# A change to a kernel

A Trainium2 kernel in raw Bass. Each change is traced through the code before it is run; then its result is given, and at the end why.

## The inputs

The reference program's inputs, by name, type and shape:

~~~text
x: float32 [16, 112, 256]
ctx_1024: float32 [16, 375, 256]
mask_Bx1xSxS2_if1: int32 [16, 1, 112, 375]
L0_attn_Wq: float32 [256, 256]
L0_attn_bq: float32 [256]
L0_attn_Wk: float32 [256, 256]
L0_attn_bk: float32 [256]
L0_attn_Wv: float32 [256, 256]
L0_attn_bv: float32 [256]
L0_attn_Wo: float32 [256, 256]
L0_xattn_Wq: float32 [256, 256]
L0_xattn_bq: float32 [256]
L0_xattn_Wk: float32 [256, 256]
L0_xattn_bk: float32 [256]
L0_xattn_Wv: float32 [256, 256]
L0_xattn_bv: float32 [256]
L0_xattn_Wo: float32 [256, 256]
L0_xattn_bo: float32 [256]
L0_ffn_gate_w: float32 [1024, 256]
L0_ffn_up_w: float32 [1024, 256]
L0_ffn_down_w: float32 [256, 1024]
L0_ffn_s_in: float32 [1]
L0_ffn_s_in_down: float32 [1]
~~~

## The kernel

This version passes the check below. Parts that the changes do not touch are left out, as marked.

~~~python
from contextlib import ExitStack
import concourse.bass as bass
from concourse import mybir
FP32, BF16, I32 = mybir.dt.float32, mybir.dt.bfloat16, mybir.dt.int32
RMAX = bass.bass_isa.ReduceOp.max
ALU, ACT, AX = mybir.AluOpType, mybir.ActivationFunctionType, mybir.AxisListType
# ... lines 7 to 12 stand in the diff
NE = D // P
HM = H // NE
NPAIR = H // 2
BLK = 16
NT = B * TOK // P
NEG_SELF = -1.0e9
PEN = -(2.0 ** 100)
EPS = 1e-5
HALF = TOK // 2
SCALE = DH ** -0.5
# ... lines 23 to 32 left out
class Links(Count):
    def __init__(self, eng, sem):
        super().__init__()
        self.eng, self.sem = eng, sem
    def __call__(self, ins):
        self.n += 1
        ins.then_inc(self.sem, 1)
        self.eng.wait_ge(self.sem, self.value())
def wait(eng, sem, value):
    if isinstance(value, int) and value <= 0:
        return
    eng.wait_ge(sem, value)
def staged(step, depth):
    for turn in range(B + depth - 1):
        step(lambda s: (turn - s, (turn - s) % 2, (turn - s) // 2) if 0 <= turn - s < B else None)
def feed_forward(nc, stack, xsx, varp, minus_half, q_w, identb, alpha, gs, out):
    scope = ExitStack()
    def sb(name, shape, dt=FP32):
        return scope.enter_context(nc.sbuf_tensor(name, shape, dt))
# ... lines 52 to 96 left out
    def halves(k):
# ... lines 98 to 103 left out
        return sum(len(halves(j)) for j in range(k))
# ... lines 105 to 113 left out
    with nc.Block() as block:
        @block.sync
        def _(sp):
            sp.wait_ge(s["nmr"], 1)
            for b, row, tile, off, n in pieces():
                sp.dma_start(xt[off:off + n, tile, :], xsx[row:row + n, b, :]).then_inc(x_in[tile // 2], 16)
            rows = out.rearrange("b t d -> (b t) d").rearrange("(n p) d -> p n d", p=P)
            for p in range(NPT):
                sp.wait_ge(s["y"], p + 1)
                sp.dma_start(rows[:, 2 * p:2 * p + 2, :], ores[:, p % 2]).then_inc(stored[p % 2], 16)
            for r in range(2):
                sp.wait_ge(stored[r], 16 * ((NPT + 1 - r) // 2))
        @block.vector
        def _(dve):
            link = Links(dve, s["link"])
            dve.tensor_scalar(varp[:], xsx[:, :, D + 1], EPS, None, ALU.add).then_inc(s["var"], 1)
# ... lines 130 to 135 left out
            dve.scalar_tensor_tensor(out=xsx[:, :, D], in0=xsx[:, :, D], scalar=-1.0, in1=xsx[:, :, D + 1],
                                     op0=ALU.mult, op1=ALU.mult).then_inc(s["nmr"], 1)
# ... lines 138 to 161 left out
            def hidden(p, a):
# ... lines 163 to 165 left out
                dve.scalar_tensor_tensor(
                    out=unit[:, p % 2, a * FF:(a + 1) * FF].rearrange("p (c f) -> p c f", c=2), in0=up_ps[:],
                    scalar=neg_alpha[:, 1:2], in1=silu[:, a].rearrange("p (c f) -> p c f", c=2),
                    op0=ALU.mult, op1=ALU.mult).then_inc(s["hidden"], 1)
# ... lines 170 to 197 left out
        def _(pool):
            pool.wait_ge(s["var"], 1)
            pool.tensor_tensor(xsx[:, :, D + 1], varp[:], minus_half[:], ALU.pow).then_inc(s["pow"], 1)
            def product(k, c, done):
                bs = in_blocks(c)
                pool.tensor_tensor(blocks(qv[:, k % 2, c]), blocks(r16[:, c]), spread(sc8[:, k % 2, bs], bs.stop - bs.start),
                                   ALU.mult).then_inc(done, 1)
            for k in range(TURNS + 1):
# ... lines 206 to 213 left out
                if k < TURNS:
                    pool.wait_ge(s["inv"], k + 1)
                    for c in halves(k):
                        bs = in_blocks(c)
                        pool.tensor_tensor(blocks(unit_t[:, c]), blocks(unit[:, k % 2, c]),
                                           spread(inv[:, bs], bs.stop - bs.start), ALU.mult).then_inc(s["t"], 1)
        @block.scalar
        def _(act):
# ... lines 222 to 225 left out
            def normal(k):
                act.wait_ge(x_in[k], 16 * sum(tile // 2 == k for _, _, tile, _, _ in pieces()))
                wait(act, s["t"], first_half(k - 1))
                for a in range(2):
                    tile = 2 * k + a
                    act.activation(unit[:, k % 2, HC + a * D:HC + (a + 1) * D], xt[:, tile, 0:D], ACT.Identity,
                                   bias=xt[:, tile, D:D + 1], scale=xt[:, tile, D + 1:D + 2]).then_inc(s["norm"], 1)
            def magnitude(k, n):
                c = halves(k)[n]
                act.wait_ge(s["t"], first_half(k) + n + 1)
                act.activation(mag[:, c], unit_t[:, c], ACT.Abs, scale=FP4_SHIFT).then_inc(s["mag"], 1)
            def gated(p, a):
# ... lines 238 to 240 left out
                act.activation(silu[:, a].rearrange("p (c f) -> p c f", c=2), gate_ps[:], ACT.Silu,
                               scale=neg_alpha[:, 0:1]).then_inc(s["silu"], 1)
# ... lines 243 to 322 left out
def decoder_layer(nc, x, ctx_in, mask, a_wq, a_bq, a_wk, a_bk, a_wv, a_bv, a_wo,
                  c_wq, c_bq, c_wk, c_bk, c_wv, c_bv, c_wo, c_bo,
                  w_gate, w_up, w_down, s_in, s_in_down, out):
    with ExitStack() as stack:
        attention = ExitStack()
        def sb(name, shape, dt=FP32):
            return attention.enter_context(nc.sbuf_tensor(name, shape, dt))
        def keep(name, shape, dt=FP32):
            return stack.enter_context(nc.sbuf_tensor(name, shape, dt))
        def sem(name):
            return stack.enter_context(nc.semaphore(name))
        xsx = keep("xsx", [TOK, B, D + 2])
        xs, mv = xsx[:, :, 0:D], xsx[:, :, D:D + 2]
        identb = keep("identb", [P, P], BF16)
# ... lines 337 to 339 left out
        varp = keep("varp", [TOK, B])
        minus_half = keep("minus_half", [TOK, B])
        all_stats = sb("all_stats", [TOK, B, 6])
        stats = all_stats[:, 0:2]
        resid = sb("resid", [TOK, 2, D])
        mvt = sb("mvt", [TOK, 2, 2])
# ... lines 346 to 351 stand in the diff
        cq, ck, cv, cwo = (sb(n, [P, NE, D]) for n in ("cq", "ck", "cv", "cwo"))
        abq, abk, cbq, cbk = (sb(n, [P, NE]) for n in ("abq", "abk", "cbq", "cbk"))
        abv = sb("abv", [TOK, D])
        cbv = sb("cbv", [KP, D])
        cbo = sb("cbo", [TOK, D])
        xn = sb("xn", [TOK, 2, D])
        xnT = sb("xnT", [P, 2, NE, TOK])
        qz = sb("qz", [P, 2, NE, HM, TOK])
        qT = sb("qT", [P, 2, NE, TOK])
# ... lines 361 to 366 stand in the diff
        den = sb("den", [P, 3, TOK])
# ... lines 368 to 376 stand in the diff
        wide = attention.enter_context(nc.psum_tensor("wide", [P, 2, 512], FP32))
        WB = 3 * 2 * FF // BLK // B
        raw_w = sb("raw_w", [P, 3, 2 * FF])
        wmax = sb("wmax", [P, 3])
        gmax = sb("gmax", [P, 3])
        glob = sb("glob", [P, 5])
# ... lines 383 to 392 left out
        def two_heads(ap):
            return ap.rearrange("p (n s d) -> p n s d", s=2, d=DH)
        def pair_output(h):
            c, j = h // 2 // 4, h // 2 % 4
            return head_out[32 * j:32 * j + 32, c * TOK:(c + 1) * TOK]
        def pair_values(rows, r, kc, h):
            return v[0:rows, r, kc, h // 2, h % 2:h % 2 + 2, :].rearrange("p s d -> p (s d)")
        def blocks(ap):
            return ap.rearrange("p (n s) -> p n s", s=BLK)
        def over_blocks(ap, rows, n):
            return ap.unsqueeze(2).to_broadcast([rows, n, BLK])
        def block_scales(dve, link, src, bufs, g0, g1, meanwhile=None):
            amax, sc, e, sc8, inv = bufs
            link(dve.tensor_reduce(amax, src, AX.X, ALU.max, apply_absolute_value=True))
# ... lines 407 to 424 left out
        ld_x, ld_w, ld_c, ld_f = sem("ld_x"), sem("ld_w"), sem("ld_c"), sem("ld_f")
        w_max, w_gmax = sem("w_max"), sem("w_gmax")
        made, pad0 = sem("made"), sem("pad0")
        w_ps, w_sb = sem("w_ps"), sem("w_sb")
        stats_done, rstd_done = sem("stats_done"), sem("rstd_done")
        dve_link, pool_link = sem("dve_link"), sem("pool_link")
        banks = [buf[:, a] for buf in scores for a in range(2)]
        with nc.Block() as block:
            @block.sync
            def _(sp):
                sp.dma_start(xs, x.rearrange("b t d -> t b d")).then_inc(ld_x, 16)
                for n, w in enumerate((a_wq, a_wk, a_wv, a_wo)):
                    sp.dma_start(raw[:, n], w.rearrange("(a p) e -> p a e", p=P)).then_inc(ld_w, 16)
                for dst, w in ((cq, c_wq), (ck, c_wk), (cv, c_wv), (cwo, c_wo)):
                    sp.dma_start(dst[:], w.rearrange("(a p) e -> p a e", p=P)).then_inc(ld_c, 16)
                with nc.allow_non_contiguous_dma(reason="biases, one value per partition"):
                    for dst, bias in ((abq, a_bq), (abk, a_bk), (cbq, c_bq), (cbk, c_bk)):
                        sp.dma_start(dst[:], bias.rearrange("(a p) -> p a", p=P)).then_inc(ld_c, 16)
                for dst, bias, rows in ((abv, a_bv, TOK), (cbv, c_bv, KP), (cbo, c_bo, TOK)):
                    sp.dma_start(dst[:], bias.unsqueeze(0).to_broadcast([rows, D])).then_inc(ld_c, 16)
                for n, s in enumerate((s_in, s_in_down)):
                    sp.dma_start(gs[:, n:n + 1], s.unsqueeze(0).to_broadcast([P, 1])).then_inc(ld_c, 16)
                for n, w in enumerate((w_gate, w_up)):
                    sp.dma_start(raw_w[:, n].rearrange("p (n e) -> p n e", e=D),
                                 w.rearrange("(n p) e -> p n e", p=P)).then_inc(ld_f, 16)
                sp.dma_start(raw_w[:, 2].rearrange("p (n e) -> p n e", e=FF),
                             w_down.rearrange("(n p) e -> p n e", p=P)).then_inc(ld_f, 16)
            n_const = 4 + 4 + 3 + 2
            @block.gpsimd
            def _(pool):
                pool.memset(identf[:], 0.0).then_inc(pad0, 1)
# ... lines 456 to 462 stand in the diff
                pool.affine_select(out=own[:], in_=own[:], compare_op=ALU.is_ge, fill=0.0, base=0,
                                   pattern=[[-DH, HM]], channel_multiplier=1).then_inc(pool_link, 1)
                pool.affine_select(out=corners[:], in_=corners[:], compare_op=ALU.not_equal, fill=NEG_SELF,
                                   base=TOK - 1, pattern=[[0, 4], [-1, TOK]],
                                   channel_multiplier=1).then_inc(pool_link, 1)
                pool.wait_ge(pool_link, 2)
                pool.affine_select(out=own[:], in_=own[:], compare_op=ALU.is_ge, fill=0.0, base=DH - 1,
                                   pattern=[[DH, HM]], channel_multiplier=-1).then_inc(made, 1)
# ... lines 471 to 476 stand in the diff
            def _(pe):
                pe.wait_ge(made, 2)
                pe.wait_ge(ld_w, 64)
                for n, bank in enumerate(banks):
                    for c in range(NE):
# ... lines 482 to 491 left out
            def _(dve):
# ... lines 493 to 497 left out
                for b in range(B):
                    last = dve.bn_stats(all_stats[:, b], xs[:, b, :])
                link(last)
                for b in range(B):
                    last = dve.bn_aggr(mv[:, b, :], all_stats[:, b])
                link(last)
                dve.tensor_scalar(varp[:], mv[:, :, 1], EPS, None, ALU.add).then_inc(stats_done, 1)
        s = {n: sem("a_" + n) for n in (
            "xn", "xnT_ps", "small_read", "qk_ps", "qT", "qz", "v_ps", "s_ps", "max", "sm_ps", "exp",
            "rden", "prob", "pT_ps", "pT", "pv", "oT", "y_ps", "y_read", "link_d", "w_scale", "w_t")}
        wblk = [x[:, 0:WB] for x in blk]
        def weight_maxima(dve):
            dve.wait_ge(ld_f, 48)
            for n in range(3):
                dve.tensor_reduce(wmax[:, n:n + 1], raw_w[:, n], AX.X, ALU.max,
                                  apply_absolute_value=True).then_inc(w_max, 1)
        def global_scales(dve, link):
# ... lines 515 to 517 left out
            link(dve.tensor_scalar(glob[:, 0:3], glob[:, 0:3], FP8_MAX * FP4_MAX, None, ALU.mult))
            dve.tensor_scalar(alpha[:, 2:3], glob[:, 2:3], gs[:, 1:2], None, ALU.mult)
            link(dve.tensor_scalar(alpha[:, 0:2], glob[:, 0:2], gs[:, 0:1], None, ALU.mult))
            dve.reciprocal(alpha[:], alpha[:])
            for k, bit in enumerate((1.0, 1.0 + 2.0 ** -23)):
                for n in range(3):
                    dve.tensor_scalar(g_w[:, k, n], ones[:], glob[:, n:n + 1], bit, ALU.mult, ALU.mult)
                dve.tensor_scalar(g_x[:, k, 0:HB], ones[0:TOK, 0:HB], gs[0:TOK, 1:2], bit, ALU.mult, ALU.mult)
                dve.tensor_scalar(g_x[:, k, HB:], ones[0:TOK, 0:XB], gs[0:TOK, 0:1], bit, ALU.mult, ALU.mult)
        w_part = raw_w[:].rearrange("p w f -> p (w f)").rearrange("p (b f) -> p b f", b=B)
        q_part = q_w[:].rearrange("p w f -> p (w f)").rearrange("p (b f) -> p b f", b=B)
        g_part = g_w[:].rearrange("p k w n -> p k (w n)").rearrange("p k (b n) -> p k b n", b=B)
        in_ctx, in_mask = [sem(f"in_ctx{r}") for r in range(2)], [sem(f"in_mask{r}") for r in range(2)]
# ... lines 531 to 537 stand in the diff
                for b in range(2):
                    load_context(sp, b, b)
                    load_mask(sp, b, b)
            @block.vector
            def _(dve):
                link = Links(dve, s["link_d"])
                dve.wait_ge(rstd_done, 1)
                def half_max(q, u):
                    b, r, _ = q
                    wait(dve, s["s_ps"], 2 * b + u + 1)
                    dve.tensor_reduce(negmax[0:TOK, u, 0:HM],
                                      scores[u][0:TOK, :, 0:4 * TOK].rearrange("p a (h k) -> p a h k", h=4),
                                      AX.X, ALU.max, negate=True).then_inc(s["max"], 1)
                def half_sum(q, u):
                    b, r, _ = q
                    wait(dve, s["exp"], 2 * b + u + 1)
                    link(dve.tensor_reduce(den[0:TOK, u, 0:HM], ex[0:TOK, r, u * HM:(u + 1) * HM],
                                           AX.X, ALU.add))
                    dve.reciprocal(rden[0:TOK, u, 0:HM], den[0:TOK, u, 0:HM]).then_inc(s["rden"], 1)
                def step(seq):
                    if seq(0) and seq(0)[0] == 1:
                        weight_maxima(dve)
                    if seq(0) and seq(0)[0] == 2:
                        global_scales(dve, link)
                    if q := seq(3):
                        half_sum(q, 1)
                    if q := seq(2):
                        b, r, _ = q
                        link(dve.tensor_scalar(w_s[:], w_part[:, b], 1.0, None, ALU.mult))
                        block_scales(dve, link, blocks(w_s[:]), wblk, g_part[:, 0, b], g_part[:, 1, b],
                                     lambda: half_max(q, 0)).then_inc(s["w_scale"], 1)
                    if q := seq(4):
                        b, r, _ = q
                        wait(dve, s["y_ps"], b + 1)
                        dve.tensor_tensor(resid[:, r], xs[:, b, :], small[0:TOK, 0:D],
                                          ALU.add).then_inc(s["y_read"], 1)
                        dve.wait_ge(s["y_read"], b + 1)
                        link(dve.bn_stats(stats[:, r], resid[:, r]))
                        dve.tensor_scalar(xs[:, b, :], resid[:, r], 1.0, None, ALU.mult)
                        link(dve.bn_aggr(mvt[:, r], stats[:, r]))
                        dve.tensor_scalar(mv[:, b, :], mvt[:, r], 1.0, None, ALU.mult)
                    if q := seq(2):
                        half_sum(q, 0)
                        half_max(q, 1)
                    if q := seq(0):
                        b, r, _ = q
                        wait(dve, s["xnT_ps"], b - 1)
                        dve.tensor_scalar(xn[:, r], xs[:, b, :], mv[:, b, 0:1], rstd[:, b, 0:1],
                                          ALU.subtract, ALU.mult).then_inc(s["xn"], 1)
                    if q := seq(2):
                        b, r, _ = q
                        wait(dve, s["w_t"], b + 1)
                        link(round_fp4(dve, link, w_t[:], w_e[:], r16[:, 0:WB * BLK]))
                        dve.tensor_tensor(q_part[:, b].rearrange("p (n s) -> p n s", s=BLK),
                                          blocks(r16[:, 0:WB * BLK]), over_blocks(wblk[3], P, WB), ALU.mult)
                        wait(dve, s["v_ps"], b + 1)
                        wait(dve, s["pv"], b - 1)
                        dve.tensor_tensor(v[0:TOK, r, 0, :, 0:3:2, :], two_heads(small[0:TOK, 0:D]),
                                          two_heads(abv[:]), ALU.add).then_inc(s["small_read"], 1)
                staged(step, 5)
            @block.scalar
            def _(act):
                def half_exp(q, u):
# ... lines 601 to 603 left out
                    act.activation(ex[0:TOK, r, u * HM:(u + 1) * HM].rearrange("p (a h) t -> p a (h t)", a=2),
                                   scores[u][0:TOK, :, 0:4 * TOK], ACT.Exp).then_inc(s["exp"], 1)
# ... lines 606 to 611 left out
                def step(seq):
                    if q := seq(3):
                        b, r, _ = q
                        wait(act, s["pv"], b + 1)
                        wait(act, s["y_ps"], b - 1)
                        act.copy(oT[:, r].rearrange("p g t -> p (g t)"), head_out[:, 0:NE * TOK]).then_inc(s["oT"], 1)
                    if q := seq(0):
                        b, r, _ = q
                        wait(act, s["xnT_ps"], b + 1)
                        wait(act, s["v_ps"], b - 1)
                        act.copy(xnT[:, r].rearrange("p a t -> p (a t)"), small[:, 0:NE * TOK]).then_inc(s["small_read"], 1)
                    if q := seq(2):
                        half_pT(q, 0)
                    if q := seq(1):
                        half_exp(q, 0)
                    if q := seq(0):
                        b, r, _ = q
                        wait(act, s["qk_ps"], b + 1)
                        wait(act, s["qz"], 2 * b - 2)
                        wait(act, s["s_ps"], 2 * b - 2)
                        for m in range(NE):
                            act.activation(qT[:, r, m], small[:, m * TOK:(m + 1) * TOK],
                                           ACT.Identity, bias=abq[:, m:m + 1]).then_inc(s["qT"], 1)
                        for m in range(NE):
                            last = act.activation(kT[:, r, m, 0:TOK], small[:, (NE + m) * TOK:(NE + m + 1) * TOK],
                                                  ACT.Identity, bias=abk[:, m:m + 1])
                        last.then_inc(s["small_read"], 1)
                    if q := seq(2):
                        half_pT(q, 1)
                    if q := seq(1):
                        half_exp(q, 1)
                staged(step, 4)
            @block.gpsimd
            def _(pool):
                def normalise(q, u):
                    b, r, _ = q
                    wait(pool, s["rden"], 2 * b + u + 1)
                    half = ex[0:TOK, r, u * HM:(u + 1) * HM]
                    pool.tensor_tensor(half, half, rden[0:TOK, u, 0:HM].unsqueeze(2).to_broadcast([TOK, HM, TOK]),
                                       ALU.mult).then_inc(s["prob"], 1)
                def step(seq):
                    if seq(0) and seq(0)[0] == 1:
                        pool.wait_ge(w_max, 3)
                        pool.partition_all_reduce(gmax[:], wmax[:], P, RMAX).then_inc(w_gmax, 1)
                    if q := seq(2):
                        normalise(q, 1)
                    if q := seq(1):
                        b, r, _ = q
                        wait(pool, s["w_scale"], b + 1)
                        pool.tensor_tensor(blocks(w_t[:]), blocks(w_s[:]), over_blocks(wblk[4], P, WB),
                                           ALU.mult).then_inc(s["w_t"], 1)
                    if q := seq(1):
                        normalise(q, 0)
                    if q := seq(0):
                        b, r, _ = q
                        wait(pool, s["s_ps"], 2 * b - 2)
                        for m in range(NE):
                            wait(pool, s["qT"], 2 * b + m + 1)
                            pool.tensor_tensor(qz[:, r, m], qT[:, r, m].unsqueeze(1).to_broadcast([P, HM, TOK]),
                                               own[:].unsqueeze(2).to_broadcast([P, HM, TOK]),
                                               ALU.mult).then_inc(s["qz"], 1)
                staged(step, 3)
            @block.tensor
            def _(pe):
                def score(q, u):
                    b, r, _ = q
                    wait(pe, s["qz"], 2 * b + u + 1)
                    wait(pe, s["exp"], 2 * b + u - 1)
                    for a in range(2):
                        pe.matmul(scores[u][0:TOK, a, 0:4 * TOK], identb[0:TOK, 0:TOK],
                                  corners[:].rearrange("p h k -> p (h k)"), start=True, stop=False,
                                  skip_group_check=True)
# ... lines 684 to 695 left out
                def transpose_probs(q, u):
                    b, r, _ = q
                    wait(pe, s["prob"], 2 * b + u + 1)
# ... lines 699 to 704 left out
                def use_small():
                    if uses.n:
                        pe.wait_ge(s["small_read"], uses.value())
                    uses.n += 1
                def step(seq):
                    if q := seq(3):
# ... lines 711 to 713 left out
                        for h in range(H):
                            last = pe.matmul(pair_output(h), pair_values(TOK, r, 0, h), pT[:, r, h, :],
                                             start=(h < H // NE and h % 2 == 0), stop=(h % 2 == 1),
                                             skip_group_check=True)
                        last.then_inc(s["pv"], 1)
                    if q := seq(0):
                        b, r, _ = q
                        wait(pe, s["xn"], b + 1)
# ... lines 722 to 725 left out
                        last.then_inc(s["xnT_ps"], 1)
                    if q := seq(1):
                        if not seq(0):
                            pe.wait_ge(s["small_read"], uses.value())
# ... lines 730 to 732 left out
                    if q := seq(3):
                        b, r, _ = q
                        wait(pe, s["oT"], b + 1)
                        pe.wait_ge(s["small_read"], uses.value())
                        for c in range(NE):
                            last = pe.matmul(small[0:TOK, 0:D], oT[:, r, c, :], woT[:, c, :],
# ... lines 739 to 745 left out
                    if q := seq(0):
                        b, r, _ = q
                        use_small()
                        for n, w in enumerate((wqT, wkT)):
                            for m in range(NE):
                                o = (n * NE + m) * TOK
                                for c in range(NE):
                                    last = pe.matmul(small[:, o:o + TOK], w[:, c, m * P:(m + 1) * P], xnT[:, r, c, :],
# ... lines 754 to 758 left out
                        transpose_probs(q, 1)
                    if q := seq(1):
                        b, r, _ = q
                        use_small()
                        for c in range(NE):
                            last = pe.matmul(small[0:TOK, 0:D], xnT[:, r, c, :], wvT[:, c, :],
# ... lines 765 to 800 stand in the diff
                def unit_max(q, kc, u):
                    b, r, _ = q
                    wait(dve, s["s_ps"], 6 * b + 2 * kc + u + 1)
                    dve.tensor_reduce(negmax[0:KP, u, :],
                                      scores[u][0:KP, :, 0:HM * HALF].rearrange("p a (h t) -> p t a h", h=HM),
                                      AX.XY, ALU.max, negate=True).then_inc(s["max"], 1)
                def head_sum(q, kc, u):
# ... lines 808 to 815 stand in the diff
                        unit_max(q, 0, 0)
                    if q := seq(3):
                        head_sum(q, 2, 1)
                    if q := seq(2):
                        unit_max(q, 0, 1)
                        head_sum(q, 0, 0)
                        b, r, _ = q
                        wait(dve, s["v_ps"], b + 1)
                        wait(dve, s["pv"], 3 * b - 3)
                        for kc in range(NKC):
                            last = dve.tensor_tensor(
                                v[0:KP, r, kc, :, 0:3:2, :],
                                two_heads(wide[0:KP, kc // 2, (kc % 2) * D:(kc % 2 + 1) * D]),
                                two_heads(cbv[:]), ALU.add)
                        last.then_inc(s["wide_read"], 1)
                        unit_max(q, 1, 0)
# ... lines 832 to 846 stand in the diff
                        unit_max(q, 2, 0)
                        head_sum(q, 1, 1)
                        unit_max(q, 2, 1)
                        head_sum(q, 2, 0)
# ... lines 851 to 862 stand in the diff
                def unit_exp(q, kc, u):
# ... lines 864 to 872 stand in the diff
                    if q := seq(0):
                        b, r, _ = q
                        wait(act, s["xnT_ps"], b + 1)
                        wait(act, s["q_ps"], b - 1)
                        act.copy(xnT[:, r].rearrange("p a t -> p (a t)"), small[:, 0:NE * TOK]
                                 ).then_inc(s["small_read"], 1)
                    if q := seq(1):
                        unit_exp(q, 0, 1)
                    if q := seq(0):
                        b, r, _ = q
                        wait(act, s["ctxT_ps"], b + 1)
                        wait(act, s["v_ps"], b - 1)
                        act.copy(ctxT[:, r], wide[:, :, 0:KEYS]).then_inc(s["wide_read"], 1)
                        wait(act, s["q_ps"], b + 1)
                        wait(act, s["qz"], 2 * b - 2)
                        for m in range(NE):
                            last = act.activation(qT[:, r, m], small[:, m * TOK:(m + 1) * TOK],
                                                  ACT.Identity, bias=cbq[:, m:m + 1])
                            last.then_inc(s["qT"], 1)
                        act.wait_ge(s["qT"], 2 * b + 2)
                        act.sem_inc(s["small_read"], 1)
                    if q := seq(1):
                        unit_exp(q, 1, 0)
                    if q := seq(1):
                        unit_exp(q, 1, 1)
                    if q := seq(2):
                        b, r, _ = q
                        wait(act, s["pv"], 3 * b + 3)
                        wait(act, s["y_ps"], b - 1)
                        act.copy(oT[:, r].rearrange("p g t -> p (g t)"), head_out[:, 0:NE * TOK]).then_inc(s["oT"], 1)
                    if q := seq(1):
                        unit_exp(q, 2, 0)
                    if q := seq(0):
                        b, r, _ = q
                        wait(act, s["k_ps"], b + 1)
                        wait(act, s["s_ps"], 6 * b - 6)
                        for m in range(NE):
# ... lines 910 to 915 stand in the diff
            @block.gpsimd
            def _(pool):
# ... lines 918 to 926 stand in the diff
                    if q := seq(1):
                        normalise(q, 0)
                    if q := seq(0):
                        b, r, _ = q
# ... lines 931 to 939 stand in the diff
            @block.tensor
            def _(pe):
                small_uses, wide_uses = Count(), Count()
                def use(region, uses):
                    if uses.n:
                        pe.wait_ge(s[region], uses.value())
                    uses.n += 1
# ... lines 947 to 959 stand in the diff
                    wait(pe, s["max"], 6 * b + 2 * kc + u + 1)
                    for m in range(NE):
                        last = pe.matmul(scores[u][0:KP, m, 0:HM * HALF], identb[0:KP, 0:KP],
                                         negmax[0:KP, u, :].unsqueeze(1).to_broadcast([KP, HM, HALF]),
                                         start=False, stop=True, skip_group_check=True)
                    last.then_inc(s["sm_ps"], 1)
                def head_outputs(q, kc, chunk):
                    b, r, _ = q
                    if chunk == 0:
                        wait(pe, s["prob"], 3 * b + kc + 1)
# ... lines 970 to 976 stand in the diff
                        last.then_inc(s["pv"], 1)
                def input_T(q):
                    b, r, _ = q
                    wait(pe, s["xn"], b + 1)
                    use("small_read", small_uses)
                    for c in range(NE):
                        last = pe.transpose(small[:, c * TOK:(c + 1) * TOK], xn[:, r, c * P:(c + 1) * P],
                                            identf[0:TOK, 0:TOK])
                    last.then_inc(s["xnT_ps"], 1)
                def query(q):
                    use("small_read", small_uses)
                    for m in range(NE):
                        for c in range(NE):
                            last = pe.matmul(small[:, m * TOK:(m + 1) * TOK], cq[:, c, m * P:(m + 1) * P],
                                             xnT[:, q[1], c, :], start=(c == 0), stop=(c == NE - 1))
                    last.then_inc(s["q_ps"], 1)
                def context_T(q):
                    b, r, half = q
                    wait(pe, in_ctx[r], 16 * half + 16)
                    use("wide_read", wide_uses)
                    for c in range(NE):
                        for kc in range(NKC):
                            last = pe.transpose(wide[:, c, kc * KP:(kc + 1) * KP],
                                                ctx_sb[:, r, kc, c * P:(c + 1) * P], identf[0:KP, 0:KP])
                    last.then_inc(s["ctxT_ps"], 1)
# ... lines 1002 to 1026 left out
                def step(seq):
                    new, now, old = seq(0), seq(1), seq(2)
                    if now:
                        wait(pe, s["qz"], 2 * now[0] + 2)
                        wait(pe, s["pen"], now[0] + 1)
# ... lines 1032 to 1094 left out
~~~

## The check

Each version is built for the chip and then run in the instruction-level simulator with its race detector on. The run must end, and the outputs must be finite and agree with the reference within bounds. A version can fail by a data race, a semaphore race, a deadlock, NaN or inf, wrong values, a read of memory that it has not written, or a refusal by the build. The simulator fills memory that was never written with NaN and refuses most reads of bytes that still belong to an earlier tile. The race detector takes semaphore waits and drains, with what follows from them, as order. Queue order serves between TensorE's matmuls and transposes, except in the row-tile case below; on another engine it does not order a compute instruction's write after an earlier compute instruction's read, whatever the distance. It also counts as data races, when nothing orders them, two engines on one PSUM bank and 32-partition quadrant, reads included; two matmuls from different row tiles of one tiling mode into one bank and quadrant; and two Pool instructions in which different Q7 cores both read or both write the same 16 partitions, the cores being counted from each operand's start partition. A wait on an engine's compute instruction covers its earlier compute instructions. Most reads of SBUF or PSUM bytes last written under another tensor's name are refused, padding included.

## Change 1, to the kernel above

~~~diff
--- before.py
+++ after.py
@@ -7,6 +7,7 @@
 B, TOK, D = 16, 112, 256
 H, DH = 16, 16
 KEYS = 375
+GROUP = 4
 NKC, KP = 3, 125
 FF = 1024
 P = 128
@@ -346,6 +347,7 @@
         rstd = sb("rstd", [TOK, B, 1])
         identf = sb("identf", [P, P])
         own = sb("own", [P, HM])
+        own4 = sb("own4", [P, GROUP])
         corners = sb("corners", [TOK, 4, TOK], BF16)
         raw = sb("raw", [P, 4, NE, D])
         wqT, wkT, wvT, woT = (sb(n, [P, NE, D]) for n in ("wqT", "wkT", "wvT", "woT"))
@@ -361,6 +363,8 @@
         kT = sb("kT", [P, 2, NE, KEYS])
         v = sb("v", [P, 2, NKC, NPAIR, 3, DH])
         ex = sb("ex", [P, 3, H, TOK])
+        ex2 = ex[:].rearrange("p c h t -> p c (h t)").rearrange("p c (g t s) -> p c g t s", g=NPAIR, s=2)
+        qz4 = qz[:].rearrange("p r m h t -> p r m (h t)")[:, :, :, 0:GROUP * TOK].rearrange("p r m (h t) -> p r m h t", h=GROUP)
         pT = sb("pT", [TOK, 2, H, TOK])
         oT = sb("oT", [P, 2, NE, TOK])
         negmax = sb("negmax", [P, 2, HALF], BF16)
@@ -368,9 +372,8 @@
         rden = sb("rden", [P, 3, TOK])
         ctx_sb = sb("ctx_sb", [KP, 2, NKC, D])
         ctxT = sb("ctxT", [P, 2, NE, KEYS])
-        mask_sb = sb("mask_sb", [TOK, 2, KEYS], I32)
-        pen = sb("pen", [TOK, 2, NKC, KP], BF16)
-        ytmp = sb("ytmp", [TOK, D])
+        mask_sb = sb("mask_sb", [P, 2, 2, KEYS], I32)
+        pen = sb("pen", [P, 2, 2, NKC, KP], BF16)
         scores = [attention.enter_context(nc.psum_tensor(f"scores{i}", [P, 2, 512], FP32)) for i in range(2)]
         head_out = attention.enter_context(nc.psum_tensor("head_out", [P, 512], FP32))
         small = attention.enter_context(nc.psum_tensor("small", [P, 512], FP32))
@@ -456,7 +459,9 @@
                 pool.memset(identb[:], 0.0).then_inc(pad0, 1)
                 pool.memset(own[:], SCALE).then_inc(pad0, 1)
                 pool.memset(corners[:], 0.0).then_inc(pad0, 1)
-                pool.wait_ge(pad0, 4)
+                pool.memset(own4[:], SCALE).then_inc(pad0, 1)
+                pool.memset(mask_sb[:], 0).then_inc(pad0, 1)
+                pool.wait_ge(pad0, 6)
                 for m in (identf, identb):
                     pool.affine_select(out=m[:], in_=m[:], compare_op=ALU.not_equal, fill=1.0, base=0,
                                        pattern=[[-1, P]], channel_multiplier=1).then_inc(made, 1)
@@ -471,6 +476,14 @@
                 pool.affine_select(out=corners[:], in_=corners[:], compare_op=ALU.not_equal, fill=NEG_SELF,
                                    base=TOK - 1, pattern=[[0, 4], [1, TOK]],
                                    channel_multiplier=-1).then_inc(made, 1)
+                for n in range(2):
+                    rows = own4[n * 64:(n + 1) * 64]
+                    pool.affine_select(out=rows, in_=rows, compare_op=ALU.is_ge, fill=0.0, base=0,
+                                       pattern=[[-DH, GROUP]], channel_multiplier=1).then_inc(pool_link, 1)
+                    pool.wait_ge(pool_link, 3 + n)
+                    pool.affine_select(out=rows, in_=rows, compare_op=ALU.is_ge, fill=0.0, base=DH - 1,
+                                       pattern=[[DH, GROUP]], channel_multiplier=-1).then_inc(made, 1)
+                pool.wait_ge(made, 6)
                 pool.wait_ge(stats_done, 1)
                 pool.tensor_tensor(rstd[:, :, 0], varp[:], minus_half[:], ALU.pow).then_inc(rstd_done, 1)
             @block.tensor
@@ -531,7 +544,9 @@
         def load_context(sp, b, r):
             sp.dma_start(ctx_sb[:, r], ctx_in[b].rearrange("(p c) e -> p c e", c=NKC)).then_inc(in_ctx[r], 16)
         def load_mask(sp, b, r):
-            sp.dma_start(mask_sb[:, r], mask[b, 0]).then_inc(in_mask[r], 16)
+            halves = mask[b, 0].rearrange("(u t) k -> t u k", u=2)
+            for n in range(2):
+                sp.dma_start(mask_sb[64 * n:64 * n + HALF, r], halves).then_inc(in_mask[r], 16)
         with nc.Block() as block:
             @block.sync
             def _(sp):
@@ -765,36 +780,34 @@
                                              start=(c == 0), stop=(c == NE - 1))
                         last.then_inc(s["v_ps"], 1)
                 pe.wait_ge(w_sb, 4)
-                pe.wait_ge(made, 4)
+                pe.wait_ge(made, 6)
                 pe.wait_ge(ld_c, 16 * n_const)
                 staged(step, 4)
-        def deviations(var_sem, pow_sem):
+        def deviations(var_sem, pow_sem, shift_sem):
             with nc.Block() as block:
                 @block.vector
                 def _(dve):
                     dve.tensor_scalar(varp[:], mv[:, :, 1], EPS, None, ALU.add).then_inc(var_sem, 1)
+                    dve.wait_ge(pow_sem, 1)
+                    dve.scalar_tensor_tensor(out=mv[:, :, 0], in0=mv[:, :, 0], scalar=-1.0, in1=rstd[:, :, 0],
+                                             op0=ALU.mult, op1=ALU.mult).then_inc(shift_sem, 1)
                 @block.gpsimd
                 def _(pool):
                     pool.wait_ge(var_sem, 1)
                     pool.tensor_tensor(rstd[:, :, 0], varp[:], minus_half[:], ALU.pow).then_inc(pow_sem, 1)
-        deviations(sem("var2"), sem("rstd2"))
+        deviations(sem("var2"), sem("rstd2"), sem("shift2"))
         s = {n: sem("c_" + n) for n in (
-            "xn", "pen", "xnT_ps", "small_read", "q_ps", "qT", "qz",
+            "xn", "biased", "pen", "xnT_ps", "small_read", "q_ps", "qT", "qz",
             "ctxT_ps", "wide_read", "k_ps", "v_ps", "s_ps", "max", "sm_ps", "exp", "rden", "prob",
             "pv", "oT", "y_ps", "link_d")}
         with nc.Block() as block:
             @block.sync
             def _(sp):
-                def step(seq):
-                    if q := seq(0):
-                        b, r, half = q
-                        if b < 2:
-                            return
-                        wait(sp, s["ctxT_ps"], b - 1)
-                        load_context(sp, b, r)
-                        wait(sp, s["pen"], b - 1)
-                        load_mask(sp, b, r)
-                staged(step, 1)
+                for b in range(2, B):
+                    wait(sp, s["ctxT_ps"], b - 1)
+                    load_context(sp, b, b % 2)
+                    wait(sp, s["pen"], b - 1)
+                    load_mask(sp, b, b % 2)
             @block.vector
             def _(dve):
                 link = Links(dve, s["link_d"])
@@ -808,8 +821,8 @@
                     b, r, _ = q
                     half = slice(u * HALF, (u + 1) * HALF)
                     wait(dve, s["exp"], 6 * b + 2 * kc + u + 1)
-                    link(dve.tensor_reduce(den[0:KP, kc, half], ex[0:KP, kc, :, half].rearrange("p h t -> p t h"),
-                                           AX.X, ALU.add))
+                    link(dve.tensor_reduce(den[0:KP, kc, half], ex2[0:KP, kc, :, half, :].rearrange("p g t s -> p t g s"),
+                                           AX.XY, ALU.add))
                     dve.reciprocal(rden[0:KP, kc, half], den[0:KP, kc, half]).then_inc(s["rden"], 1)
                 def step(seq):
                     if q := seq(2):
@@ -832,15 +845,10 @@
                         head_sum(q, 0, 1)
                     if q := seq(1):
                         b, r, half = q
-                        wait(dve, in_mask[r], 16 * half + 16)
+                        wait(dve, in_mask[r], 32 * half + 32)
                         wait(dve, s["s_ps"], 6 * b - 6)
-                        dve.tensor_scalar(pen[:, r], mask_sb[:, r].rearrange("t (p c) -> t c p", c=NKC), 0, PEN,
+                        dve.tensor_scalar(pen[:, r], mask_sb[:, r].rearrange("t u (p c) -> t u c p", c=NKC), 0, PEN,
                                           ALU.is_equal, ALU.mult).then_inc(s["pen"], 1)
-                    if q := seq(0):
-                        b, r, half = q
-                        wait(dve, s["xnT_ps"], b - 1)
-                        dve.tensor_scalar(xn[:, r], xs[:, b, :], mv[:, b, 0:1], rstd[:, b, 0:1],
-                                          ALU.subtract, ALU.mult).then_inc(s["xn"], 1)
                     if q := seq(2):
                         unit_max(q, 1, 1)
                         head_sum(q, 1, 0)
@@ -851,12 +859,10 @@
                     if q := seq(3):
                         b, r, _ = q
                         wait(dve, s["y_ps"], b + 1)
-                        link(dve.tensor_tensor(ytmp[:], small[0:TOK, 0:D], cbo[:], ALU.add))
-                        link(dve.tensor_tensor(resid[:, r], xs[:, b, :], ytmp[:], ALU.add))
-                        link(dve.bn_stats(stats[:, r], resid[:, r]))
-                        dve.tensor_scalar(xs[:, b, :], resid[:, r], 1.0, None, ALU.mult).then_inc(s["small_read"], 1)
-                        link(dve.bn_aggr(mvt[:, r], stats[:, r]))
-                        dve.tensor_scalar(mv[:, b, :], mvt[:, r], 1.0, None, ALU.mult)
+                        wait(dve, s["biased"], b + 1)
+                        link(dve.tensor_tensor(xs[:, b, :], small[0:TOK, 0:D], xs[:, b, :], ALU.add))
+                        link(dve.bn_stats(stats[:, r], xs[:, b, :]))
+                        dve.bn_aggr(mv[:, b, :], stats[:, r]).then_inc(s["small_read"], 1)
                 staged(step, 4)
             @block.scalar
             def _(act):
@@ -864,9 +870,14 @@
                     b, r, _ = q
                     wait(act, s["sm_ps"], 6 * b + 2 * kc + u + 1)
                     wait(act, s["pv"], 3 * b + kc - 2)
-                    act.activation(ex[0:KP, kc, :, u * HALF:(u + 1) * HALF].rearrange("p (a h) t -> p a h t", a=NE),
-                                   scores[u][0:KP, :, 0:HM * HALF].rearrange("p a (h t) -> p a h t", h=HM),
+                    act.activation(ex2[0:KP, kc, :, u * HALF:(u + 1) * HALF, :].rearrange("p (a g) t s -> p a g s t", a=2),
+                                   scores[u][0:KP, :, 0:HM * HALF].rearrange("p a (g s t) -> p a g s t", s=2, t=HALF),
                                    ACT.Exp).then_inc(s["exp"], 1)
+                def normal(b):
+                    wait(act, s["xnT_ps"], b - 1)
+                    act.activation(xn[:, b % 2], xs[:, b, :], ACT.Identity, bias=mv[:, b, 0:1],
+                                   scale=rstd[:, b, 0:1]).then_inc(s["xn"], 1)
+                normal(0)
                 def step(seq):
                     if q := seq(1):
                         unit_exp(q, 0, 0)
@@ -910,6 +921,8 @@
                             last = act.activation(kT[:, r, m], wide[:, m, 0:KEYS], ACT.Identity,
                                                   bias=cbk[:, m:m + 1])
                         last.then_inc(s["wide_read"], 1)
+                        if b + 1 < B:
+                            normal(b + 1)
                     if q := seq(1):
                         unit_exp(q, 2, 1)
                 staged(step, 3)
@@ -918,9 +931,8 @@
                 def normalise(q, kc):
                     b, r, _ = q
                     wait(pool, s["rden"], 6 * b + 2 * kc + 2)
-                    pool.tensor_tensor(ex[0:KP, kc], ex[0:KP, kc],
-                                       rden[0:KP, kc, :].unsqueeze(1).to_broadcast([KP, H, TOK]),
-                                       ALU.mult).then_inc(s["prob"], 1)
+                    over = rden[0:KP, kc, :].unsqueeze(1).unsqueeze(3).to_broadcast([KP, NPAIR, TOK, 2])
+                    pool.tensor_tensor(ex2[0:KP, kc], ex2[0:KP, kc], over, ALU.mult).then_inc(s["prob"], 1)
                 def step(seq):
                     if q := seq(2):
                         normalise(q, 2)
@@ -931,9 +943,11 @@
                         wait(pool, s["s_ps"], 6 * b - 6)
                         wait(pool, s["qT"], 2 * b + 2)
                         for m in range(NE):
-                            pool.tensor_tensor(qz[:, r, m], qT[:, r, m].unsqueeze(1).to_broadcast([P, HM, TOK]),
-                                               own[:].unsqueeze(2).to_broadcast([P, HM, TOK]),
+                            pool.tensor_tensor(qz4[:, r, m], qT[:, r, m].unsqueeze(1).to_broadcast([P, GROUP, TOK]),
+                                               own4[:].unsqueeze(2).to_broadcast([P, GROUP, TOK]),
                                                ALU.mult).then_inc(s["qz"], 1)
+                        pool.wait_ge(s["xn"], b + 1)
+                        pool.tensor_tensor(xs[:, b, :], xs[:, b, :], cbo[:], ALU.add).then_inc(s["biased"], 1)
                     if q := seq(1):
                         normalise(q, 1)
                 staged(step, 3)
@@ -947,13 +961,17 @@
                 def score(q, kc, u):
                     b, r, _ = q
                     wait(pe, s["exp"], 6 * b + 2 * kc + u - 1)
+                    for n in range(2):
+                        pe.matmul(scores[u][0:KP, n, 0:HM * HALF], pen[64 * n:64 * n + HALF, r, u, kc, :],
+                                  identb[64 * n:64 * n + HALF, 64 * n:64 * n + HALF].unsqueeze(1).to_broadcast([HALF, HM, HALF]),
+                                  start=True, stop=False, skip_group_check=True)
                     for m in range(NE):
-                        pe.matmul(scores[u][0:KP, m, 0:HM * HALF], pen[:, r, kc, :],
-                                  identb[0:TOK, u * HALF:(u + 1) * HALF].unsqueeze(1).to_broadcast([TOK, HM, HALF]),
-                                  start=True, stop=False, skip_group_check=True)
-                        last = pe.matmul(scores[u][0:KP, m, 0:HM * HALF], kT[:, r, m, kc * KP:(kc + 1) * KP],
-                                         qz[:, r, m, :, u * HALF:(u + 1) * HALF],
-                                         start=False, stop=False, skip_group_check=True)
+                        for n in range(2):
+                            rows = slice(64 * n, 64 * n + 64)
+                            last = pe.matmul(scores[u][0:KP, n, m * GROUP * HALF:(m + 1) * GROUP * HALF],
+                                             kT[rows, r, m, kc * KP:(kc + 1) * KP],
+                                             qz4[rows, r, m, :, u * HALF:(u + 1) * HALF],
+                                             start=False, stop=False, skip_group_check=True)
                     last.then_inc(s["s_ps"], 1)
                 def less_max(q, kc, u):
                     b, r, _ = q
@@ -970,7 +988,9 @@
                         if kc == 0:
                             wait(pe, s["oT"], b)
                     for h in range(chunk * HM, (chunk + 1) * HM):
-                        last = pe.matmul(pair_output(h), pair_values(KP, r, kc, h), ex[0:KP, kc, h, :],
+                        c, n, g = h // HM, h % HM // GROUP, h % GROUP // 2
+                        last = pe.matmul(pair_output(h), pair_values(KP, r, kc, h),
+                                         ex2[0:KP, kc, n * GROUP + c * 2 + g, :, h % 2],
                                          start=(kc == 0 and h < H // NE and h % 2 == 0),
                                          stop=(kc == NKC - 1 and h % 2 == 1), skip_group_check=True)
                     if chunk == NE - 1:
~~~

### Trace

1. The diff, hunk by hunk.
 - `GROUP = 4`; new `own4` [P,4]; views `ex2` (over `ex`) and `qz4` (first 448 columns of each 896-column `qz` row).
 - `mask_sb` and `pen` become [P,2,2,...]; `ytmp` goes.
 - Setup Pool: two more memsets (`pad0` 6), four selects on `own4` (`pool_link` 3 and 4, `made` 5 and 6), then a wait on `made` 6.
 - `load_mask`: two DMAs, `in_mask` +32.
 - PE waits `made` 6; `deviations` gains `shift_sem` and writes -mean*rstd to `mv[:, :, 0]`.
 - Sync loop flattened. DVE: `head_sum` on `ex2`, mask wait 32, `xn` work removed, output tail shortened.
 - ACT: `unit_exp` layout, new `normal`. Pool: `normalise` layout, `qz4`, new `biased`.
 - PE: scores split by 64-row halves, one bank per half; `head_outputs` indexes `ex2`.

2. Setup on Pool. `pad0` has memsets of identf, identb, own, corners, own4, mask_sb: six, matching the wait. `pool_link` reaches 2 before the new loop; n=0 raises it to 3 and waits for 3, n=1 raises it to 4 and waits for 4. `made` counts 2 identities, own, corners, then 5 and 6. For n=1 the operand starts at partition 64, so the cores are counted from there: core 0 handles 64-79, while the memset had core 4 there. The wait on `pad0` 6 separates those two. The later full read of `own4[:]` comes after `pool.wait_ge(made, 6)`. The n=0 and n=1 selects touch disjoint rows. Closed. Values: row p of each half keeps SCALE where 16g <= p <= 16g+15, with p counted from the half's start.

3. Mask. `mask[b, 0]` is [112,375]; "(u t) k -> t u k" gives [56,2,375], written to partitions 0-55 and 64-119. DVE converts all 128 partitions; are 56-63 and 120-127 written? `pool.memset(mask_sb[:], 0)` covers them in the setup block, under the same name. Counts: b=0 gives `in_mask[0]` 32, and the wait is 32*0+32. b=2 is loaded after `wait(sp, s["pen"], 1)`, so pen(0) is done, and gives 64; the wait is 64. b=15 has half 7, waits for 256, and eight loads give 256. Two DMAs share a semaphore, which the Trainium skill warns about for intermediate values; here the wait is always the full total, and no further load can be in flight. Closed.

4. `pen` reuse: writing pen(b) waits `s_ps` 6b-6, all scores through b-1, so slot b-2 is free. Its operands have three free dims (2,3,125). Good.

5. Score banks. For n=0 the rows are 0-55 (pen) and 0-63 (kT), all into bank 0 of `scores[u]`; for n=1 they are 64-119 and 64-127, all into bank 1. Could two row tiles meet in one bank? The pen matmul writes `scores[u][0:KP, n, ...]` and the kT matmul writes `scores[u][0:KP, n, m * GROUP * HALF:...]`: n selects both tile and bank, so no. The full-height `less_max` (K=125) enters both banks only after `max`, which follows `s_ps` on the last score matmul; the wait covers earlier ones. The next pen matmul for unit i waits `exp` i-1, so exp of i-2 and its `less_max` are done. The Trainium skill says different row tiles must not write one bank at the same time; that is satisfied.

6. Accumulation. The pen matmul starts the bank with 448 columns (1792 bytes, under 2 KiB), start=True once per bank. kT for m=0 adds to columns 0-223 and m=1 to 224-447, `less_max` to 0-447. All outputs are partitions 0-124. Operand starts agree: pen and identb both at 64n, kT and `qz4` both at 64n. `identb[64:120, 64:120]` is a true identity. Column meaning: u chosen in `pen[..., u, kc, :]`, t within the half. Matches qz4's `u * HALF` slice.

7. Head mapping. Head h = 8m + 4n + j sits at bank n, column block 4m + j. `unit_exp` reads "(g s t)": g = 2m + j//2, s = j%2, writing ex2 index 4n + 2m + j//2. `head_outputs` uses `n * GROUP + c * 2 + g` with c = h//8, n = h%8//4, g = h%4//2, and s = h%2. For h=13: c=1, n=1, g=0, index 6, s=1; from the score side m=1, n=1, j=1 gives 6, 1. Agrees. `unit_max`, `head_sum` and `normalise` act over all heads, so the permutation does not matter to them. `less_max` broadcasts over eight blocks of t. Agrees.

8. Is the `unit_exp` operand legal? It has four free dims (2,4,2,56). The Trainium skill's SBUF page gives an operand as step/count pairs in a 4-D tensor layout, with the partition count separate. Moreover the output's a and g have steps 896 and 224 and merge to 8, and the input's g, s, t are contiguous. Whether the builder holds activation to fewer dims is not shown; this stays a small risk. The other new operands have at most three free dims: `over` [125,8,112,2], the `head_sum` view [125,56,8,2].

9. `qz4` order: Pool waits `s_ps` 6b-6 and `qT` 2b+2; PE waits `qz` 2b+2. Slot r frees as before. Only columns 0-447 are written and read.

10. `normal`. b=0 runs before the loop with no effective wait; xn slot 0 is fresh. normal(b+1) waits `xnT_ps` b, so transpose b-1, which used that slot, is done. In turn 15 it is skipped, giving 16 increments. PE `input_T(b)` waits `xn` b+1, supplied in ACT turn b-1; ACT's turn b-1 needs transposes only through b-1. No cycle there. `mv` and `rstd` come from the preceding block, where DVE waits `pow_sem` before using rstd.

11. xs chain. ACT reads xs(b), `mv[:, b, 0:1]`, increments `xn`; Pool waits `xn` b+1, adds cbo, increments `biased`; DVE waits `biased` b+1, adds `small`, and only then overwrites `mv[:, b, :]`. Reads precede writes by semaphores. Pool waits for `xn` after its qz work, and ACT produces it a turn earlier, so no deadlock. cbo was loaded before; PE waits `ld_c` in an earlier block.

12. DVE tail. The add and `bn_stats` are linked; `bn_aggr` is not linked but increments `small_read`. Does the write of `stats[:, r]` two batches later race its read? `link` waits in the following `head_sum` calls are on later DVE instructions and cover `bn_aggr`. `small_read` still gets one increment here, after the PSUM read. Closed. `bn_aggr` restores raw mean and variance in `mv`, which the feed-forward needs for its own `nmr`.

13. `ex2` reuse: `unit_exp` waits `pv` 3b+kc-2, i.e. the previous batch's same kc. Unchanged and still over the same bytes. Space: +16+3000+1500-1024 = 3492 bytes per partition; the total cannot be formed because allocation lines are left out.

14. Weighing. No ordering or indexing fault was found. The riskiest access is the 64-row score matmuls, closed by n choosing both the row tile and the bank. Residual risks are the four-free-dim activation and the unseen space total. The forecast is a pass.

Verdict before the run: it passes the check (chance of passing: 80 in 100).

### Result

The version passed the check. It also gave the right result on a Trainium2 chip.

## Why change 1 passed

A near version failed with a data race:

~~~text
RaceCondition: Serialization hazard (Pool instruction with Q7 core 0 reading SBUF partitions 64-79 then Pool instruction with Q7 core 4 reading SBUF partitions 64-79): the earlier instruction is Pool instruction #21 and engine Pool is only synchronized with Pool instructions through #20 when the current instruction issues; two Q7 cores both reading, or both writing, the same 16 SBUF partitions at the same time can corrupt data and hang the Pool engine (seen on trn2 hardware). Make the Pool engine wait for the earlier instruction's completion before it issues the current one.
Earlier instruction:
[cut]
~~~

From that version to this one:

~~~diff
--- before.py
+++ after.py
@@ -484,4 +484,5 @@
                     pool.affine_select(out=rows, in_=rows, compare_op=ALU.is_ge, fill=0.0, base=DH - 1,
                                        pattern=[[DH, GROUP]], channel_multiplier=-1).then_inc(made, 1)
+                pool.wait_ge(made, 6)
                 pool.wait_ge(stats_done, 1)
                 pool.tensor_tensor(rstd[:, :, 0], varp[:], minus_half[:], ALU.pow).then_inc(rstd_done, 1)
~~~

The easiest place to break is the new `own4` loop in the setup block. For n=1, `rows` starts at partition 64, so core 0 serves partitions 64-79. The `ALU.pow` on `rstd[:, :, 0]` starts at partition 0 and spans `TOK` = 112 rows, so core 4 serves 64-79. Queue order does not keep those cores apart. `pool.wait_ge(made, 6)` does: identf, identb, own and corners give 4, the two last `own4` selects give 5 and 6.

The near version lacks only that line. Its message names core 0, then core 4, both reading 64-79. The cut message does not name the pair, but the printed code does: only the n=1 selects start at partition 64, the first of them is waited for, and the pow is the next Pool instruction, so the pair is the last n=1 select and the pow. "Only synchronized … through #20" fits: the wait for `pool_link` 4 covers the first n=1 select, and `stats_done` is a DVE semaphore.

The deciding rule comes from the message and the check's core count: two cores reading, or both writing, the same 16 partitions need a completion wait. The plain 16k map of the Trainium skill's GPSIMD page is the start-0 case.

Earlier start-0 selects on `own` and `corners` are covered by the wait for `pool_link` 3. Before the change these printed selects and the pow all started at partition 0, so their core maps agreed.

The trace in hindsight. The forecast was right, but step 2 covered the real risk only in part. It counted cores from partition 64 and quoted the wait on `made` 6, yet used it for the later read of `own4[:]`, not for the pow next on Pool, which is what the near run shows. Step 14 named the score matmuls as riskiest instead.

Step 4 is false: "all scores through b-1". Each batch gives 6 `s_ps` increments, so 6b-6 means through b-2; its slot conclusion still holds.

The other counts recompute, including 3492 bytes. Steps 8 and 13 left open the four-free-dim activation and the unseen space total; the pass settles that both build.

To carry over. When a change adds Pool instructions on a slice that starts at partition 64, check the next Pool instruction on those partitions from start 0 for a wait on the slice's last instruction, even where they share no tensor.
